# Mamba selective-scan block with parallel gated FFN on layer-normalised rows

A Trainium2 kernel in raw Bass, and a series of changes to it. Each change is traced through the code, then its result is given.

Each engine has one hand-written instruction stream and loops over the NB batch rows with `Fori` (SyncE writes the first and last ones out); one pass has 32 steps, four channel tiles times eight pairs of states. At each step VectorE forms `drive` in one of two PSUM slots and runs the scan into a four-slot ring `h`, ScalarE makes `decay`, GpSimd multiplies `h` by `Cs`, and TensorE sums the states into `yT`. The layer norms, FFN, projections and B/C spreading of this and the neighbouring rows are slotted between these steps through two shared PSUM banks, each counted by a `filled` and a `drained` semaphore. SyncE loads `X`, spills the FFN sum in `RES` to `out`, reloads it and stores the finished row. Ordering, including reuse of a buffer within one engine, comes from explicit semaphore waits, several of them preloaded by start-up memsets.

## The inputs

The reference program's inputs, by name, type and shape:

~~~text
L0_attn_x: float32 [32, 512, 256]
L0_attn_ln_g: float32 [256]
L0_attn_ln_b: float32 [256]
L0_attn_W_in: float32 [256, 1024]
L0_attn_conv_w: float32 [512, 1, 4]
L0_attn_conv_b: float32 [512]
L0_attn_W_xp: float32 [512, 48]
L0_attn_W_dt: float32 [16, 512]
L0_attn_dt_bias: float32 [512]
L0_attn_A_log: float32 [512, 16]
L0_attn_D_skip: float32 [512]
L0_attn_W_out: float32 [512, 256]
L0_ffn_w_gate: int32 [768, 256]
L0_ffn_w_up: int32 [768, 256]
L0_ffn_w_down: int32 [256, 768]
~~~

## The kernel

This version passes the check below.

~~~python
from contextlib import ExitStack
import concourse.bass as bass
from concourse import mybir
ALU = mybir.AluOpType
ACT = mybir.ActivationFunctionType
F32 = mybir.dt.float32
BF16 = mybir.dt.bfloat16
I32 = mybir.dt.int32
P = 128
EPS = 1e-5
QUANT = 1.0 / 127.0
SMALL = 0.02
THIRD_ROOT = 3.0 ** -0.5
SLOT_FILLS = {
    0: [("SPREAD", 4)], 1: [("SPREAD", 5)], 2: [("SPREAD", 6)], 3: [("SPREAD", 7), ("TURN", 3)],
    4: [("DT", 3)], 5: [("OUT", 0)], 6: [("OUT", 1), ("LN", 0), ("LN", 1)], 9: [("LN2", 0), ("LN2", 1)],
    10: [("GATE", 0), ("GATE", 1)], 11: [("GATE", 2), ("TURN", 0)], 12: [("GATE", 3), ("XI", 0)],
    13: [("GATE", 4)], 14: [("GATE", 5)], 15: [("XI", 1)], 16: [("XI", 2), ("Z", 0)],
    17: [("XI", 3)], 18: [("UP", 0), ("Z", 2)], 19: [("UP", 1), ("TURN", 1)], 20: [("UP", 2), ("Z", 3), ("Z", 1)],
    21: [("UP", 3)], 22: [("UP", 4)], 23: [("UP", 5), ("XP", 0)], 24: [("DOWN", 0)],
    25: [("DT", 0)], 26: [("DT", 1), ("DT", 2)], 27: [("DOWN", 1), ("TURN", 2)],
    28: [("SPREAD", 0)], 29: [("SPREAD", 1)], 30: [("SPREAD", 2)], 31: [("SPREAD", 3)],
}
ACT_SLOTS = {
    0: [("SPREAD", 0)], 1: [("SPREAD", 1), ("XC3", 0)], 2: [("SPREAD", 2)], 3: [("SPREAD", 3)],
    4: [("SPREAD", 4)], 5: [("SPREAD", 5)], 6: [("SPREAD", 6)], 7: [("SPREAD", 7), ("TURN", 3), ("ZCOPY", 0)],
    9: [("DT", 3)], 10: [("LN", 0), ("LN", 1)], 13: [("LN2", 0), ("LN2", 1)],
    14: [("GATE", 0)], 15: [("GATE", 1), ("GATE", 2), ("TURN", 0)], 16: [("GATE", 3), ("XI", 0)],
    17: [("GATE", 4)], 18: [("GATE", 5), ("FFNSILU", 0), ("XI", 1)], 20: [("XI", 2), ("Z", 0)], 21: [("XI", 3)],
    22: [("Z", 2), ("TURN", 1)], 24: [("Z", 3), ("Z", 1), ("SILU", 0)],
    27: [("XP", 0)], 28: [("MID", 0)], 29: [("LOW", 0), ("DT", 0)], 30: [("DT", 1)],
    31: [("DT", 2), ("TURN", 2)],
}
DVE_SLOTS = {
    1: [("STATS", 0)], 2: [("YGATE", 3)], 4: [("XN", 0)], 6: [("OUT", 0)], 7: [("OUT", 1)], 8: [("XN2", 0), ("DT", 3)],
    10: [("YGATE", 0)], 14: [("XI", 0)], 16: [("XI", 1)], 18: [("XI", 2), ("YGATE", 1), ("UP", 0)],
    19: [("XI", 3)], 20: [("UP", 1)], 21: [("UP", 2)], 22: [("UP", 3)], 23: [("UP", 4)],
    24: [("XP", 0), ("UP", 5)], 25: [("DOWN", 0), ("LOW", 0)],
    26: [("YGATE", 2), ("DT", 0)], 27: [("DT", 1)], 28: [("DOWN", 1), ("DT", 2)],
}
POOL_SLOTS = {1: [("RSTD", 0)], 4: [("RSTD", 1)], 5: [("SUM", 0)]}
def kernel_body(
    nc: bass.Bass, x: bass.AP, ln_g: bass.AP, ln_b: bass.AP, w_in: bass.AP, conv_w: bass.AP,
    conv_b: bass.AP, w_xp: bass.AP, w_dt: bass.AP, dt_bias: bass.AP, a_log: bass.AP, d_skip: bass.AP,
    w_out: bass.AP, w_gate: bass.AP, w_up: bass.AP, w_down: bass.AP, ident: bass.AP, pick: bass.AP,
    out: bass.AP,
):
    NB, L, D = x.shape
    DI = w_out.shape[0]
    N = a_log.shape[-1]
    R = w_dt.shape[0]
    K = conv_w.shape[-1]
    HID = w_gate.shape[-1]
    TT, KD, CT, HT = L // P, D // P, DI // P, HID // P
    PAIRS = N // 2
    STEPS = CT * PAIRS
    RING = 4
    AHEAD = 4
    assert L == 512 and 3 * 2 * N + R <= P and STEPS % RING == 0
    order = []
    for s in range(STEPS):
        for name, i in SLOT_FILLS.get(s, []):
            order += [("SPREAD", 4 * i + j) for j in range(4)] if name == "SPREAD" else [(name, i)]
    stage_names = ("LN", "LN2", "GATE", "XI", "Z", "UP", "XP", "DOWN", "DT", "SPREAD")
    def opening(name, i):
        return name in stage_names and (name, i) != ("DT", CT - 1) and not (name == "SPREAD" and i >= 4 * AHEAD)
    first_order = [f for f in order if opening(*f)]
    closing_order = [("TURN", CT - 1), ("OUT", 0), ("OUT", 1)]
    def places(fills, last_bank):
        banks = [(last_bank - (len(fills) - 1 - n)) % 2 for n in range(len(fills))]
        at, used = {}, [0, 0]
        for f, bank in zip(fills, banks):
            used[bank] += 1
            at[f] = (bank, used[bank])
        return at, used
    in_pass, per_pass = places(order, 0)
    in_first, per_first = places(first_order, 0)
    in_closing, _ = places(closing_order, 0)
    ctx = ExitStack()
    with ctx:
        def sb(name, shape, dt=F32):
            return ctx.enter_context(nc.sbuf_tensor(name, shape, dt))
        def ps(name, shape):
            return ctx.enter_context(nc.psum_tensor(name, shape, F32))
        def sem(name):
            return ctx.enter_context(nc.semaphore(name))
        W_in = sb("W_in", [P, KD, 2 * DI])
        W_out = sb("W_out", [P, CT, D])
        W_g = sb("W_g", [P, KD, HID])
        W_u = sb("W_u", [P, KD, HID])
        W_d = sb("W_d", [P, HT, D])
        W_x = sb("W_x", [P, CT, 3 * 2 * N + R])
        W_t = sb("W_t", [R, DI])
        eye = sb("eye", [P, P])
        choose = sb("choose", [3 * 2 * N, 2 * N], BF16)
        gain = sb("gain", [P, KD])
        shift = sb("shift", [P, KD])
        taps = sb("taps", [P, CT, K])
        conv_bias = sb("conv_bias", [P, CT])
        step_bias = sb("step_bias", [P, CT])
        skip = sb("skip", [P, CT])
        negA = sb("negA", [P, CT, N])
        c_eps = sb("c_eps", [P, 2 * TT])
        spare = sb("spare", [P, 1])
        c_bias = sb("c_bias", [P, 3])
        X = sb("X", [P, TT, D])
        XN = sb("XN", [P, TT, D])
        XNT = sb("XNT", [P, KD, L])
        XHT = sb("XHT", [P, KD, L])
        stats = sb("stats", [P, TT, 6])
        moments = sb("moments", [P, TT, 2])
        rstd = sb("rstd", [P, 2, TT])
        HG = sb("HG", [P, HT, L])
        RES = sb("RES", [P, TT, D])
        CPRE = sb("CPRE", [P, CT, L])
        XC = sb("XC", [P, CT, L])
        DELTA = sb("DELTA", [P, CT, L])
        Z = sb("Z", [P, CT, TT * P])
        pieces = sb("pieces", [3 * 2 * N, L], BF16)
        Bs = sb("Bs", [P, N, L])
        Cs = sb("Cs", [P, N, L])
        YGT = sb("YGT", [P, CT, L])
        decay = sb("decay", [P, RING, 2, L])
        h = sb("h", [P, RING, 2, L])
        turnbuf = sb("turnbuf", [P, L])
        Zlate = XN[:, :, :].rearrange("p a b -> p (a b)").rearrange("p (c f) -> p c f", c=2)
        rest = XNT[:, 0, :]
        dt_in = XNT[0:R, 1, :]
        mid_low = XNT[64:64 + 2 * N, 1, 0:L // 2].bitcast(BF16)
        t_e, t_l, t_u = CPRE[:, 0, :], CPRE[:, 1, :], CPRE[:, 2, :]
        late_u = CPRE[:, CT - 1, :]
        general = [ps("general0", [P, L]), ps("general1", [P, L])]
        yT = ps("yT", [P, TT * P])
        du = ps("du", [P, 1, L])
        drive = ps("drive", [P, 2, 2, L])
        filled = [sem("filled0"), sem("filled1")]
        drained = [sem("drained0"), sem("drained1")]
        weights_in = sem("weights_in")
        ints_in = sem("ints_in")
        ints_made = sem("ints_made")
        a_made = sem("a_made")
        x_in = sem("x_in")
        consts_made = sem("consts_made")
        stats_seen = sem("stats_seen")
        moments_made = sem("moments_made")
        pow_step = sem("pow_step")
        rstd_made = sem("rstd_made")
        xn_made = sem("xn_made")
        xh_made = sem("xh_made")
        sum_made = sem("sum_made")
        silu_gate_made = sem("silu_gate_made")
        conv_step = sem("conv_step")
        conv_scaled = sem("conv_scaled")
        u_made = sem("u_made")
        u_moved = sem("u_moved")
        z_silu_made = sem("z_silu_made")
        z_made = sem("z_made")
        high_made = sem("high_made")
        mid_made = sem("mid_made")
        rest_made = sem("rest_made")
        pieces_made = sem("pieces_made")
        softplus_step = sem("softplus_step")
        softplus_parts = sem("softplus_parts")
        delta_step = sem("delta_step")
        delta_made = sem("delta_made")
        du_made = sem("du_made")
        skip_made = sem("skip_made")
        decay_made = sem("decay_made")
        drive_made = sem("drive_made")
        scanned = sem("scanned")
        weighted = sem("weighted")
        summed = sem("summed")
        gated = sem("gated")
        spilled = sem("spilled")
        reloaded = sem("reloaded")
        stored = sem("stored")
        x_v = x.rearrange("b (t p) d -> b p t d", p=P)
        out_v = out.rearrange("b (t p) d -> b p t d", p=P)
        def at_fill(when, name, i):
            b, late = when
            if b is None:
                return in_first[name, i]
            if isinstance(b, str):
                bank, n = in_closing[name, i]
                return bank, per_first[bank] + NB * per_pass[bank] + n
            bank, n = in_pass[name, i]
            base = per_first[bank] + n - (per_pass[bank] if late else 0)
            assert base > 0 and (not late or in_first[name, i] == (bank, base))
            return bank, per_pass[bank] * b + base
        def wait_filled(eng, when, name, i):
            bank, n = at_fill(when, name, i)
            eng.wait_ge(filled[bank], n)
            return general[bank], drained[bank]
        def wait_drained(eng, when, name, i):
            bank, n = at_fill(when, name, i)
            eng.wait_ge(drained[bank], n)
        def wait_all_drained(eng, when, name, which):
            latest = {}
            for i in which:
                bank, n = (in_closing if isinstance(when[0], str) else in_pass)[name, i]
                if bank not in latest or n > latest[bank][0]:
                    latest[bank] = (n, i)
            for n, i in latest.values():
                wait_drained(eng, when, name, i)
        block = ctx.enter_context(nc.Block())
        @block.sync
        def _(sp):
            sp.dma_start(HG[:, 0:3, :].bitcast(I32).rearrange("p a b -> p (a b)").rearrange("p (k n) -> p k n", k=KD),
                         w_gate.rearrange("(k p) n -> p k n", p=P)).then_inc(ints_in, 16)
            sp.dma_start(HG[:, 3:6, :].bitcast(I32).rearrange("p a b -> p (a b)").rearrange("p (k n) -> p k n", k=KD),
                         w_up.rearrange("(k p) n -> p k n", p=P)).then_inc(ints_in, 16)
            sp.dma_start(CPRE[:, 0:3, :].bitcast(I32).rearrange("p a b -> p (a b)").rearrange("p (k n) -> p k n", k=HT),
                         w_down.rearrange("(k p) n -> p k n", p=P)).then_inc(ints_in, 16)
            sp.dma_start(X[:, :, :], x_v[0]).then_inc(x_in, 16)
            sp.dma_start(eye[:, :], ident).then_inc(weights_in, 16)
            sp.dma_start(W_in[:, :, :], w_in.rearrange("(k p) n -> p k n", p=P)).then_inc(weights_in, 16)
            sp.dma_start(W_out[:, :, :], w_out.rearrange("(k p) n -> p k n", p=P)).then_inc(weights_in, 16)
            sp.dma_start(W_x[:, :, :], w_xp.rearrange("(k p) n -> p k n", p=P)).then_inc(weights_in, 16)
            sp.dma_start(W_t[:, :], w_dt).then_inc(weights_in, 16)
            sp.dma_start(choose[:, :], pick).then_inc(weights_in, 16)
            for tile, vector in ((gain, ln_g), (shift, ln_b), (conv_bias, conv_b), (step_bias, dt_bias), (skip, d_skip)):
                sp.dma_start(tile[:, :], vector).then_inc(weights_in, 16)
            sp.dma_start(taps[:, :, :], conv_w).then_inc(weights_in, 16)
            sp.dma_start(negA[:, :, :], a_log).then_inc(weights_in, 16)
            def spill(when, row):
                wait_all_drained(sp, when, "DOWN", range(2))
                sp.dma_start(out_v[row], RES[:, :, :]).then_inc(spilled, 16)
            def load_x(row):
                sp.dma_start(X[:, :, :], x_v[row]).then_inc(x_in, 16)
            def finish(when, b, row):
                sp.wait_ge(spilled, 16 * b)
                sp.dma_start(RES[:, :, :], out_v[row]).then_inc(reloaded, 16)
                wait_all_drained(sp, when, "OUT", range(2))
                sp.dma_start(out_v[row], RES[:, :, :]).then_inc(stored, 16)
            spill((None, 0), 0)
            load_x(1)
            spill((0, 0), 1)
            load_x(2)
            with sp.Fori(1, NB - 2) as b:
                finish((b, 0), b + 1, b - 1)
                spill((b, 0), b + 1)
                load_x(b + 2)
            finish((NB - 2, 0), NB - 1, NB - 3)
            spill((NB - 2, 0), NB - 1)
            load_x(NB - 1)
            finish((NB - 1, 0), NB, NB - 2)
            wait_all_drained(sp, (NB - 1, 0), "DOWN", range(2))
            finish(("end", 0), NB, NB - 1)
            sp.wait_ge(stored, 16 * NB)
        @block.tensor
        def _(pe):
            def open_bank(when, name, i):
                bank, n = at_fill(when, name, i)
                if not (when[0] is None and n == 1):
                    pe.wait_ge(drained[bank], n - 1)
                return general[bank], filled[bank]
            def turned(when, name, i, k):
                pe.wait_ge(xn_made if name == "LN" else xh_made, k + 1)
                bank, done = open_bank(when, name, i)
                for t in range(TT):
                    last = pe.transpose(bank[:, t * P:(t + 1) * P], XN[:, t, i * P:(i + 1) * P], eye[:, :])
                last.then_inc(done, 1)
            def product(when, name, i, weight, moving, tiles):
                bank, done = open_bank(when, name, i)
                for c in range(tiles):
                    w = weight(c)
                    last = pe.matmul(bank[0:w.shape[-1], :], w, moving(c), start=(c == 0), stop=(c == tiles - 1))
                last.then_inc(done, 1)
            def stage(when, name, i, k):
                if name in ("LN", "LN2"):
                    turned(when, name, i, k)
                elif name == "GATE":
                    if i == 0:
                        wait_all_drained(pe, when, "LN", range(KD))
                    product(when, name, i, lambda c: W_g[:, c, i * P:(i + 1) * P], lambda c: XNT[:, c, :], KD)
                elif name == "UP":
                    product(when, name, i, lambda c: W_u[:, c, i * P:(i + 1) * P], lambda c: XNT[:, c, :], KD)
                elif name == "XI":
                    if i == 0:
                        wait_all_drained(pe, when, "LN2", range(KD))
                    product(when, name, i, lambda c: W_in[:, c, i * P:(i + 1) * P], lambda c: XHT[:, c, :], KD)
                elif name == "Z":
                    bank, done = open_bank(when, name, i)
                    for t in range(TT):
                        for c in range(KD):
                            last = pe.matmul(bank[:, t * P:(t + 1) * P], XHT[:, c, t * P:(t + 1) * P],
                                             W_in[:, c, DI + i * P:DI + (i + 1) * P],
                                             start=(c == 0), stop=(c == KD - 1))
                    last.then_inc(done, 1)
                elif name == "XP":
                    pe.wait_ge(u_made, k + 1)
                    product(when, name, 0, lambda c: W_x[:, c, :],
                            lambda c: late_u if c == CT - 1 else XC[:, c, :], CT)
                elif name == "DOWN":
                    wait_all_drained(pe, when, "UP", range(HT))
                    bank, done = open_bank(when, name, i)
                    for t in range(2):
                        for c in range(HT):
                            last = pe.matmul(bank[:, t * D:(t + 1) * D], HG[:, c, (2 * i + t) * P:(2 * i + t + 1) * P],
                                             W_d[:, c, :], start=(c == 0), stop=(c == HT - 1))
                    last.then_inc(done, 1)
                elif name == "DT":
                    pe.wait_ge(high_made, k + 1)
                    product(when, name, i, lambda c: W_t[:, i * P:(i + 1) * P], lambda c: dt_in, 1)
            def spread(when, k, i):
                pe.wait_ge(pieces_made, k + 1)
                for j, row in enumerate((2 * i, 2 * i + 1, N + 2 * i, N + 2 * i + 1)):
                    bank, done = open_bank(when, "SPREAD", 4 * i + j)
                    pe.matmul(bank[:, :], choose[:, row:row + 1].to_broadcast([3 * 2 * N, P]), pieces[:, :],
                              start=True, stop=True).then_inc(done, 1)
            def turn_back(when, i, count):
                pe.wait_ge(gated, count)
                bank, done = open_bank(when, "TURN", i)
                for t in range(TT):
                    last = pe.transpose(bank[:, t * P:(t + 1) * P], turnbuf[:, t * P:(t + 1) * P], eye[:, :])
                last.then_inc(done, 1)
            def project(when, i):
                wait_drained(pe, when, "TURN", CT - 1)
                bank, done = open_bank(when, "OUT", i)
                for t in range(2):
                    for c in range(CT):
                        last = pe.matmul(bank[:, t * D:(t + 1) * D], YGT[:, c, (2 * i + t) * P:(2 * i + t + 1) * P],
                                         W_out[:, c, :], start=(c == 0), stop=(c == CT - 1))
                last.then_inc(done, 1)
            def add_step(b, s):
                tile, pair = divmod(s, PAIRS)
                pe.wait_ge(weighted, PAIRS + STEPS * b + s + 1)
                if pair == 0:
                    pe.wait_ge(gated, CT * b + tile + 1)
                if pair == PAIRS - 1:
                    pe.wait_ge(skip_made, CT * b + tile + 1)
                    for t in range(TT):
                        pe.matmul(yT[:, t * P:(t + 1) * P], turnbuf[:, t * P:(t + 1) * P], eye[:, :],
                                  is_transpose=True, start=False, stop=False, skip_group_check=True)
                for j in range(2):
                    for t in range(TT):
                        last = pe.matmul(yT[:, t * P:(t + 1) * P], h[:, s % RING, j, t * P:(t + 1) * P], eye[:, :],
                                         is_transpose=True, start=(pair == 0 and j == 0 and t == 0),
                                         stop=(pair == PAIRS - 1 and j == 1), skip_group_check=True)
                last.then_inc(summed, 1)
            pe.wait_ge(weights_in, 16 * 13)
            pe.wait_ge(ints_made, 3)
            pe.wait_ge(consts_made, 2)
            for name, i in first_order:
                if name != "SPREAD":
                    stage((None, 0), name, i, 0)
                elif i % 4 == 0:
                    spread((None, 0), 0, i // 4)
            with pe.Fori(0, NB) as b:
                for s in range(STEPS):
                    for name, i in SLOT_FILLS.get(s, []):
                        if name == "SPREAD":
                            spread((b, 0), b + 1 if i < AHEAD else b, i)
                        elif name == "TURN":
                            turn_back((b, 0), i, CT * b + (1 if i == CT - 1 else i + 2))
                        elif name == "OUT":
                            project((b, 0), i)
                        else:
                            stage((b, 0), name, i, b if (name, i) == ("DT", CT - 1) else b + 1)
                    add_step(b, s)
            turn_back(("end", 0), CT - 1, CT * NB + 1)
            project(("end", 0), 0)
            project(("end", 0), 1)
        @block.scalar
        def _(act):
            def copy_out(when, name, i, target):
                bank, done = wait_filled(act, when, name, i)
                nc.scalar.activation(target, bank[:, :], ACT.Copy).then_inc(done, 1)
            def stage(when, name, i, k, first=False):
                if name == "LN":
                    copy_out(when, name, i, XNT[:, i, :])
                elif name == "LN2":
                    bank, done = wait_filled(act, when, name, i)
                    nc.scalar.activation(XHT[:, i, :], bank[:, :], ACT.Identity, bias=shift[:, i:i + 1],
                                         scale=gain[:, i:i + 1]).then_inc(done, 1)
                elif name == "GATE":
                    copy_out(when, name, i, HG[:, i, :])
                elif name == "FFNSILU":
                    wait_all_drained(act, when, "GATE", range(HT))
                    nc.scalar.activation(HG[:, :, :], HG[:, :, :], ACT.Silu).then_inc(silu_gate_made, 1)
                elif name == "XI":
                    if not first:
                        act.wait_ge(delta_made, CT * k)
                    bank, _ = wait_filled(act, when, name, i)
                    nc.scalar.activation(CPRE[:, i, :], bank[:, :], ACT.Identity, bias=conv_bias[:, i:i + 1],
                                         scale=taps[:, i, K - 1:K]).then_inc(conv_scaled, 1)
                elif name == "Z":
                    if i < 2 and not first:
                        act.wait_ge(gated, CT * (k - 1) + i + 2)
                    copy_out(when, name, i, Z[:, i, :] if i < 2 else Zlate[:, i - 2, :])
                elif name == "SILU":
                    wait_all_drained(act, when, "XI", range(CT))
                    if not first:
                        act.wait_ge(skip_made, CT * k - 1)
                    nc.scalar.activation(XC[:, 0:CT - 1, :], CPRE[:, 0:CT - 1, :], ACT.Silu)
                    nc.scalar.activation(late_u, late_u, ACT.Silu).then_inc(u_made, 1)
                    wait_all_drained(act, when, "Z", range(CT))
                    nc.scalar.activation(Z[:, 0:2, :], Z[:, 0:2, :], ACT.Silu)
                    nc.scalar.activation(Zlate, Zlate, ACT.Silu).then_inc(z_silu_made, 1)
                elif name == "XP":
                    bank, _ = wait_filled(act, when, name, 0)
                    nc.scalar.activation(pieces[:, :], bank[0:3 * 2 * N, :], ACT.Copy)
                    nc.scalar.activation(dt_in, bank[3 * 2 * N:3 * 2 * N + R, :], ACT.Copy).then_inc(high_made, 1)
                elif name == "MID":
                    wait_drained(act, when, "XP", 0)
                    nc.scalar.activation(pieces[32:64, :], rest[32:64, :], ACT.Copy)
                    nc.scalar.activation(mid_low, rest[64:96, :], ACT.Copy).then_inc(mid_made, 1)
                elif name == "LOW":
                    act.wait_ge(rest_made, k + 1)
                    nc.scalar.activation(pieces[64:96, :], rest[64:96, :], ACT.Copy).then_inc(pieces_made, 1)
                elif name == "DT":
                    if not (first and i == 0):
                        act.wait_ge(delta_made, CT * k + i)
                    act.wait_ge(u_made, k + 1)
                    if not first:
                        act.wait_ge(decay_made, STEPS * (k - 1) + PAIRS * (i + 1))
                    bank, done = wait_filled(act, when, name, i)
                    nc.scalar.activation(t_e, bank[:, :], ACT.Abs, bias=step_bias[:, i:i + 1]).then_inc(softplus_step, 1)
                    nc.scalar.activation(DELTA[:, i, :], bank[:, :], ACT.Relu, bias=step_bias[:, i:i + 1]).then_inc(done, 1)
                    n = 3 * (CT * k + i)
                    act.wait_ge(softplus_step, n + 1)
                    nc.scalar.activation(t_e, t_e, ACT.Exp, scale=-1.0).then_inc(softplus_step, 1)
                    act.wait_ge(softplus_step, n + 2)
                    nc.scalar.activation(t_u, t_e, ACT.Square, bias=c_bias[:, 0:1], scale=THIRD_ROOT)
                    nc.scalar.activation(t_l, t_e, ACT.Relu, bias=c_bias[:, 1:2]).then_inc(softplus_step, 1)
                    act.wait_ge(softplus_step, n + 3)
                    nc.scalar.activation(t_l, t_l, ACT.Ln, bias=c_bias[:, 2:3]).then_inc(softplus_parts, 1)
            def spread(when, k, i):
                act.wait_ge(drive_made, STEPS * k + i + 1)
                bank, done = wait_filled(act, when, "SPREAD", 4 * i)
                nc.scalar.activation(Bs[:, 2 * i, :], bank[:, :], ACT.Copy).then_inc(done, 1)
                bank, done = wait_filled(act, when, "SPREAD", 4 * i + 1)
                nc.scalar.activation(Bs[:, 2 * i + 1, :], bank[:, :], ACT.Copy).then_inc(done, 1)
                act.wait_ge(weighted, STEPS * k + i + 1)
                bank, done = wait_filled(act, when, "SPREAD", 4 * i + 2)
                nc.scalar.activation(Cs[:, 2 * i, :], bank[:, :], ACT.Copy).then_inc(done, 1)
                bank, done = wait_filled(act, when, "SPREAD", 4 * i + 3)
                nc.scalar.activation(Cs[:, 2 * i + 1, :], bank[:, :], ACT.Copy).then_inc(done, 1)
            def decays(b, s):
                tile, pair = divmod(s, PAIRS)
                if pair == 0:
                    act.wait_ge(delta_made, CT * b + tile + 1)
                act.wait_ge(scanned, STEPS * b + s + 1)
                for j in range(2):
                    n = 2 * pair + j
                    last = nc.scalar.activation(decay[:, s % RING, j, 1:L], DELTA[:, tile, 1:L], ACT.Exp,
                                                scale=negA[:, tile, n:n + 1])
                last.then_inc(decay_made, 1)
            act.wait_ge(weights_in, 16 * 13)
            nc.scalar.activation(negA[:, :, :], negA[:, :, :], ACT.Exp).then_inc(a_made, 1)
            act.wait_ge(a_made, 1)
            nc.scalar.activation(negA[:, :, :], negA[:, :, :], ACT.Copy, scale=-1.0).then_inc(a_made, 1)
            act.wait_ge(a_made, 2)
            act.wait_ge(consts_made, 2)
            act.wait_ge(ints_made, 3)
            for name, i in first_order:
                if name == "UP" and i == 0:
                    stage((None, 0), "FFNSILU", 0, 0, True)
                if name == "XP":
                    stage((None, 0), "SILU", 0, 0, True)
                if name not in ("UP", "DOWN", "SPREAD"):
                    stage((None, 0), name, i, 0, True)
                if name == "XP":
                    stage((None, 0), "MID", 0, 0, True)
                    stage((None, 0), "LOW", 0, 0, True)
            with act.Fori(0, NB) as b:
                for s in range(STEPS):
                    for name, i in ACT_SLOTS.get(s, []):
                        if name == "SPREAD":
                            spread((b, 1) if i < AHEAD else (b, 0), b, i)
                    decays(b, s)
                    for name, i in ACT_SLOTS.get(s, []):
                        if name == "XC3":
                            act.wait_ge(u_made, b + 1)
                            act.wait_ge(skip_made, CT * b)
                            nc.scalar.activation(XC[:, CT - 1, :], late_u, ACT.Copy).then_inc(u_moved, 1)
                        elif name == "ZCOPY":
                            act.wait_ge(z_silu_made, b + 1)
                            act.wait_ge(gated, CT * b + 1)
                            nc.scalar.activation(Z[:, 2:4, :], Zlate, ACT.Copy).then_inc(z_made, 1)
                        elif name == "TURN":
                            copy_out((b, 0), "TURN", i, YGT[:, i, :])
                        elif name != "SPREAD":
                            stage((b, 0), name, i, b if (name, i) == ("DT", CT - 1) else b + 1)
            for i in range(AHEAD):
                spread((NB, 1), NB, i)
            copy_out(("end", 0), "TURN", CT - 1, YGT[:, CT - 1, :])
        @block.vector
        def _(dve):
            def stage(when, name, i, k, first=False):
                if name == "STATS":
                    dve.wait_ge(x_in, 16 * k + 16)
                    for t in range(TT):
                        last = nc.vector.bn_stats(stats[:, t, :], X[:, t, :])
                    last.then_inc(stats_seen, 1)
                    dve.wait_ge(stats_seen, 2 * k + 1)
                    nc.vector.memset(spare[:, :], 0.0)
                    for t in range(TT):
                        last = nc.vector.bn_aggr(moments[:, t, :], stats[:, t, :])
                    last.then_inc(moments_made, 1)
                elif name == "XN":
                    if not first:
                        dve.wait_ge(z_made, k)
                    dve.wait_ge(rstd_made, 2 * k + 1)
                    for t in range(TT):
                        last = nc.vector.tensor_scalar(XN[:, t, :], X[:, t, :], moments[:, t, 0:1], rstd[:, 0, t:t + 1],
                                                       ALU.subtract, ALU.mult)
                    last.then_inc(xn_made, 1)
                    dve.wait_ge(xn_made, k + 1)
                    for t in range(TT):
                        last = nc.vector.bn_stats(stats[:, t, :], XN[:, t, :])
                    last.then_inc(stats_seen, 1)
                    dve.wait_ge(stats_seen, 2 * k + 2)
                    nc.vector.memset(spare[:, :], 0.0)
                    for t in range(TT):
                        last = nc.vector.bn_aggr(moments[:, t, :], stats[:, t, :])
                    last.then_inc(moments_made, 1)
                elif name == "XN2":
                    dve.wait_ge(rstd_made, 2 * k + 2)
                    dve.wait_ge(sum_made, k + 1)
                    bank, n = at_fill(when, "LN", KD - 1)
                    dve.wait_ge(filled[bank], n)
                    for t in range(TT):
                        last = nc.vector.tensor_scalar(XN[:, t, :], XN[:, t, :], moments[:, t, 0:1], rstd[:, 1, t:t + 1],
                                                       ALU.subtract, ALU.mult)
                    last.then_inc(xh_made, 1)
                elif name == "XI":
                    bank, done = wait_filled(dve, when, name, i)
                    dve.wait_ge(conv_scaled, CT * k + i + 1)
                    for j in range(1, K):
                        if j > 1:
                            dve.wait_ge(conv_step, 2 * (CT * k + i) + j - 1)
                        nc.vector.scalar_tensor_tensor(
                            out=CPRE[:, i, j:L], in0=bank[:, 0:L - j], scalar=taps[:, i, K - 1 - j:K - j],
                            in1=CPRE[:, i, j:L], op0=ALU.mult, op1=ALU.add,
                        ).then_inc(done if j == K - 1 else conv_step, 1)
                elif name == "UP":
                    if i == 0:
                        dve.wait_ge(silu_gate_made, k + 1)
                    bank, done = wait_filled(dve, when, name, i)
                    nc.vector.tensor_tensor(HG[:, i, :], bank[:, :], HG[:, i, :], ALU.mult).then_inc(done, 1)
                elif name == "DOWN":
                    if i == 0:
                        dve.wait_ge(sum_made, k + 1)
                        if not first:
                            dve.wait_ge(stored, 16 * (k - 1))
                    bank, done = wait_filled(dve, when, name, i)
                    nc.vector.tensor_tensor(
                        RES[:, 2 * i:2 * i + 2, :].rearrange("p t d -> p (t d)"), bank[:, :],
                        X[:, 2 * i:2 * i + 2, :].rearrange("p t d -> p (t d)"), ALU.add).then_inc(done, 1)
                elif name == "XP":
                    dve.wait_ge(high_made, k + 1)
                    bank, done = wait_filled(dve, when, name, 0)
                    nc.vector.tensor_tensor(rest[0:96, :], bank[0:96, :], pieces[:, :], ALU.subtract).then_inc(done, 1)
                elif name == "LOW":
                    dve.wait_ge(mid_made, k + 1)
                    nc.vector.tensor_tensor(rest[64:96, :], rest[64:96, :], mid_low, ALU.subtract).then_inc(rest_made, 1)
                elif name == "DT":
                    n = CT * k + i
                    dve.wait_ge(softplus_parts, n + 1)
                    nc.vector.scalar_tensor_tensor(out=t_u, in0=t_u, scalar=13.0 / 16.0, in1=t_e,
                                                   op0=ALU.add, op1=ALU.mult).then_inc(delta_step, 1)
                    dve.wait_ge(delta_step, 2 * n + 1)
                    nc.vector.tensor_tensor(t_u, t_u, t_l, ALU.min).then_inc(delta_step, 1)
                    dve.wait_ge(delta_step, 2 * n + 2)
                    nc.vector.tensor_tensor(DELTA[:, i, :], DELTA[:, i, :], t_u, ALU.add).then_inc(delta_made, 1)
            def gate_y(i, summed_count, z_count):
                dve.wait_ge(summed, summed_count)
                dve.wait_ge(z_made, z_count)
                nc.vector.tensor_tensor(turnbuf[:, :], yT[:, :], Z[:, i, :], ALU.mult).then_inc(gated, 1)
            def finish(when, b, i):
                if i == 0:
                    dve.wait_ge(spilled, 16 * min(b + 1, NB) if isinstance(when[0], str) else 16 * b + 16)
                    dve.wait_ge(reloaded, 16 * b)
                bank, done = wait_filled(dve, when, "OUT", i)
                res = RES[:, 2 * i:2 * i + 2, :].rearrange("p t d -> p (t d)")
                nc.vector.tensor_tensor(res, bank[:, :], res, ALU.add).then_inc(done, 1)
            def start_tile(b, tile):
                dve.wait_ge(delta_made, CT * b + tile + 1)
                dve.wait_ge(u_moved, b + 1)
                dve.wait_ge(drive_made, STEPS * b + PAIRS * (tile + 1))
                nc.vector.tensor_tensor(du[:, 0, :], DELTA[:, tile, :], XC[:, tile, :], ALU.mult).then_inc(du_made, 1)
            def drives(b, s):
                tile, pair = divmod(s, PAIRS)
                if pair == 0:
                    start_tile(b, tile)
                    dve.wait_ge(du_made, CT * b + tile + 1)
                if tile == 0:
                    for j in (0, 1):
                        wait_drained(dve, (b, 1) if pair < AHEAD else (b, 0), "SPREAD", 4 * pair + j)
                dve.wait_ge(scanned, RING + STEPS * b + s - 1)
                nc.vector.tensor_tensor(drive[:, s % 2, :, :], du[:, :, :].to_broadcast([P, 2, L]),
                                        Bs[:, 2 * pair:2 * pair + 2, :], ALU.mult).then_inc(drive_made, 1)
            def scan(b, s):
                dve.wait_ge(drive_made, PAIRS + STEPS * b + s + 1)
                dve.wait_ge(decay_made, STEPS * b + s + 1)
                dve.wait_ge(summed, STEPS * b + s + 1)
                nc.vector.tensor_tensor_scan(
                    h[:, s % RING, :, :].rearrange("p a b -> p (a b)"),
                    decay[:, s % RING, :, :].rearrange("p a b -> p (a b)"),
                    drive[:, s % 2, :, :].rearrange("p a b -> p (a b)"), 0.0, ALU.mult, ALU.add).then_inc(scanned, 1)
            nc.vector.memset(decay[:, :, :, 0:1], 0.0).then_inc(scanned, RING)
            nc.vector.memset(c_bias[:, 0:1], -0.75 * THIRD_ROOT)
            nc.vector.memset(c_bias[:, 1:2], -SMALL)
            nc.vector.memset(c_bias[:, 2:3], 1.0 + SMALL).then_inc(consts_made, 1)
            nc.vector.memset(yT[:, :], 0.0).then_inc(summed, RING)
            nc.vector.memset(Z[:, CT - 1, :], 0.0).then_inc(drive_made, PAIRS)
            dve.wait_ge(ints_in, 48)
            for source, weight in ((HG[:, 0:3, :], W_g), (HG[:, 3:6, :], W_u), (CPRE[:, 0:3, :], W_d)):
                nc.vector.tensor_scalar(weight[:, :, :].rearrange("p k n -> p (k n)"),
                                        source.bitcast(I32).rearrange("p a b -> p (a b)"),
                                        QUANT, None, ALU.mult).then_inc(ints_made, 1)
            stage((None, 0), "STATS", 0, 0, True)
            stage((None, 0), "XN", 0, 0, True)
            stage((None, 0), "XN2", 0, 0, True)
            for name, i in first_order:
                if name in ("XI", "UP", "DOWN", "XP", "DT"):
                    stage((None, 0), name, i, 0, True)
                if name == "XP":
                    stage((None, 0), "LOW", 0, 0, True)
            with dve.Fori(0, NB) as b:
                drives(b, 0)
                for s in range(STEPS):
                    tile, pair = divmod(s, PAIRS)
                    if s + 1 < STEPS:
                        drives(b, s + 1)
                    scan(b, s)
                    for name, i in DVE_SLOTS.get(s, []):
                        if name == "YGATE":
                            before = i == CT - 1
                            gate_y(i, RING + STEPS * b + (0 if before else PAIRS * (i + 1)), b if before else b + 1)
                        elif name == "OUT":
                            finish((b, 0), b, i)
                        else:
                            stage((b, 0), name, i, b if (name, i) == ("DT", CT - 1) else b + 1)
                    if pair == 4:
                        bank, n = at_fill((b, 0), "TURN", (tile - 1) % CT)
                        dve.wait_ge(filled[bank], n)
                        nc.vector.tensor_scalar(turnbuf[:, :], XC[:, tile, :], skip[:, tile:tile + 1], None,
                                                ALU.mult).then_inc(skip_made, 1)
            gate_y(CT - 1, RING + STEPS * NB, NB)
            finish(("end", 0), NB, 0)
            finish(("end", 0), NB, 1)
        @block.gpsimd
        def _(pool):
            def stage(name, i, k):
                if name == "RSTD":
                    pool.wait_ge(moments_made, 2 * k + i + 1)
                    nc.gpsimd.tensor_tensor(rstd[:, i, :], moments[:, :, 1], c_eps[:, TT:2 * TT], ALU.add).then_inc(pow_step, 1)
                    pool.wait_ge(pow_step, 2 * k + i + 1)
                    nc.gpsimd.tensor_tensor(rstd[:, i, :], rstd[:, i, :], c_eps[:, 0:TT], ALU.pow).then_inc(rstd_made, 1)
                else:
                    pool.wait_ge(xn_made, k + 1)
                    nc.gpsimd.tensor_tensor(X[:, :, :], X[:, :, :], XN[:, :, :], ALU.add).then_inc(sum_made, 1)
            def weigh(b, s):
                pair = s % PAIRS
                pool.wait_ge(scanned, RING + STEPS * b + s + 1)
                if s < PAIRS:
                    for j in (2, 3):
                        wait_drained(pool, (b, 1) if pair < AHEAD else (b, 0), "SPREAD", 4 * pair + j)
                hs = h[:, s % RING, :, :]
                nc.gpsimd.tensor_tensor(hs, hs, Cs[:, 2 * pair:2 * pair + 2, :], ALU.mult).then_inc(weighted, 1)
            nc.gpsimd.memset(c_eps[:, TT:2 * TT], EPS)
            nc.gpsimd.memset(c_eps[:, 0:TT], -0.5).then_inc(weighted, PAIRS)
            nc.gpsimd.memset(YGT[:, 0:CT - 1, :], 0.0).then_inc(consts_made, 1)
            pool.wait_ge(weighted, PAIRS)
            stage("RSTD", 0, 0)
            stage("RSTD", 1, 0)
            stage("SUM", 0, 0)
            with pool.Fori(0, NB) as b:
                for s in range(STEPS):
                    weigh(b, s)
                    for name, i in POOL_SLOTS.get(s, []):
                        stage(name, i, b + 1)
def _laid_out(i):
    import numpy as np
    def columns(v):
        return np.ascontiguousarray(np.asarray(v).reshape(-1, P).T)
    def tiles(m):
        return np.ascontiguousarray(np.asarray(m).reshape(-1, P, m.shape[-1]).transpose(1, 0, 2))
    w_xp = np.asarray(i["L0_attn_W_xp"])
    rank = i["L0_attn_W_dt"].shape[0]
    w_bc, w_low = w_xp[:, rank:], w_xp[:, :rank]
    n2 = w_bc.shape[1]
    pick = np.tile(np.eye(n2), (3, 1)).astype(_bf16())
    return {
        "x": np.asarray(i["L0_attn_x"]),
        "ln_g": columns(i["L0_attn_ln_g"]),
        "ln_b": columns(i["L0_attn_ln_b"]),
        "w_in": np.asarray(i["L0_attn_W_in"]),
        "conv_w": tiles(np.asarray(i["L0_attn_conv_w"])[:, 0, :]),
        "conv_b": columns(i["L0_attn_conv_b"]),
        "w_xp": np.concatenate([w_bc, w_bc, w_bc, w_low], axis=1),
        "w_dt": np.asarray(i["L0_attn_W_dt"]),
        "dt_bias": columns(i["L0_attn_dt_bias"]),
        "a_log": tiles(np.asarray(i["L0_attn_A_log"])),
        "d_skip": columns(i["L0_attn_D_skip"]),
        "w_out": np.asarray(i["L0_attn_W_out"]),
        "w_gate": np.ascontiguousarray(np.asarray(i["L0_ffn_w_gate"]).T),
        "w_up": np.ascontiguousarray(np.asarray(i["L0_ffn_w_up"]).T),
        "w_down": np.ascontiguousarray(np.asarray(i["L0_ffn_w_down"]).T),
        "ident": np.eye(P, dtype=np.float32),
        "pick": pick,
    }
def _bf16():
    import ml_dtypes
    return ml_dtypes.bfloat16
def kernel(**inputs):
    import numpy as _np
    import concourse.bacc as _bacc
    from concourse.bass_utils import run_bass_kernel_spmd as _run
    nc = _bacc.Bacc("TRN2", target_bir_lowering=False, num_devices=1)
    arrays, args = {}, []
    for name, a in _laid_out(inputs).items():
        arrays[f"in_{name}"] = a
        args.append(nc.dram_tensor(f"in_{name}", a.shape, mybir.dt.from_np(a.dtype), kind="ExternalInput").ap())
    shape = arrays["in_x"].shape
    args.append(nc.dram_tensor("out_dram", shape, F32, kind="ExternalOutput").ap())
    kernel_body(nc, *args)
    r = _run(nc, [arrays], core_ids=[0])
    return r.results[0]["out_dram"]
~~~

## The check

Each version is built for the chip and then run in the instruction-level simulator with its race detector on. The run must end, and the outputs must be finite and agree with the reference within bounds. A version can fail by a data race (a PSUM bank conflict among them), a semaphore race, a deadlock, NaN or inf, wrong values, a read of memory that it has not written, or a refusal by the build. The simulator fills memory that was never written with NaN and refuses most reads of bytes that still belong to an earlier tile.

## Change 1, to the kernel above

~~~diff
--- before.py
+++ after.py
@@ -100,8 +100,7 @@
         step_bias = sb("step_bias", [P, CT])
         skip = sb("skip", [P, CT])
         negA = sb("negA", [P, CT, N])
-        c_eps = sb("c_eps", [P, 2 * TT])
-        spare = sb("spare", [P, 1])
+        c_eps = sb("c_eps", [P, 8])
         c_bias = sb("c_bias", [P, 3])
         X = sb("X", [P, TT, D])
         XN = sb("XN", [P, TT, D])
@@ -482,8 +481,6 @@
                             copy_out((b, 0), "TURN", i, YGT[:, i, :])
                         elif name != "SPREAD":
                             stage((b, 0), name, i, b if (name, i) == ("DT", CT - 1) else b + 1)
-            for i in range(AHEAD):
-                spread((NB, 1), NB, i)
             copy_out(("end", 0), "TURN", CT - 1, YGT[:, CT - 1, :])
         @block.vector
         def _(dve):
@@ -494,7 +491,6 @@
                         last = nc.vector.bn_stats(stats[:, t, :], X[:, t, :])
                     last.then_inc(stats_seen, 1)
                     dve.wait_ge(stats_seen, 2 * k + 1)
-                    nc.vector.memset(spare[:, :], 0.0)
                     for t in range(TT):
                         last = nc.vector.bn_aggr(moments[:, t, :], stats[:, t, :])
                     last.then_inc(moments_made, 1)
@@ -511,7 +507,6 @@
                         last = nc.vector.bn_stats(stats[:, t, :], XN[:, t, :])
                     last.then_inc(stats_seen, 1)
                     dve.wait_ge(stats_seen, 2 * k + 2)
-                    nc.vector.memset(spare[:, :], 0.0)
                     for t in range(TT):
                         last = nc.vector.bn_aggr(moments[:, t, :], stats[:, t, :])
                     last.then_inc(moments_made, 1)
@@ -578,7 +573,6 @@
             def start_tile(b, tile):
                 dve.wait_ge(delta_made, CT * b + tile + 1)
                 dve.wait_ge(u_moved, b + 1)
-                dve.wait_ge(drive_made, STEPS * b + PAIRS * (tile + 1))
                 nc.vector.tensor_tensor(du[:, 0, :], DELTA[:, tile, :], XC[:, tile, :], ALU.mult).then_inc(du_made, 1)
             def drives(b, s):
                 tile, pair = divmod(s, PAIRS)
@@ -588,7 +582,6 @@
                 if tile == 0:
                     for j in (0, 1):
                         wait_drained(dve, (b, 1) if pair < AHEAD else (b, 0), "SPREAD", 4 * pair + j)
-                dve.wait_ge(scanned, RING + STEPS * b + s - 1)
                 nc.vector.tensor_tensor(drive[:, s % 2, :, :], du[:, :, :].to_broadcast([P, 2, L]),
                                         Bs[:, 2 * pair:2 * pair + 2, :], ALU.mult).then_inc(drive_made, 1)
             def scan(b, s):
@@ -646,7 +639,7 @@
             def stage(name, i, k):
                 if name == "RSTD":
                     pool.wait_ge(moments_made, 2 * k + i + 1)
-                    nc.gpsimd.tensor_tensor(rstd[:, i, :], moments[:, :, 1], c_eps[:, TT:2 * TT], ALU.add).then_inc(pow_step, 1)
+                    nc.gpsimd.tensor_scalar(rstd[:, i, :], moments[:, :, 1], EPS, None, ALU.add).then_inc(pow_step, 1)
                     pool.wait_ge(pow_step, 2 * k + i + 1)
                     nc.gpsimd.tensor_tensor(rstd[:, i, :], rstd[:, i, :], c_eps[:, 0:TT], ALU.pow).then_inc(rstd_made, 1)
                 else:
@@ -660,8 +653,7 @@
                         wait_drained(pool, (b, 1) if pair < AHEAD else (b, 0), "SPREAD", 4 * pair + j)
                 hs = h[:, s % RING, :, :]
                 nc.gpsimd.tensor_tensor(hs, hs, Cs[:, 2 * pair:2 * pair + 2, :], ALU.mult).then_inc(weighted, 1)
-            nc.gpsimd.memset(c_eps[:, TT:2 * TT], EPS)
-            nc.gpsimd.memset(c_eps[:, 0:TT], -0.5).then_inc(weighted, PAIRS)
+            nc.gpsimd.memset(c_eps[:, :], -0.5).then_inc(weighted, PAIRS)
             nc.gpsimd.memset(YGT[:, 0:CT - 1, :], 0.0).then_inc(consts_made, 1)
             pool.wait_ge(weighted, PAIRS)
             stage("RSTD", 0, 0)
~~~

It drops the closing SPREAD copies after the ScalarE loop, the `drive_made` wait in `start_tile`, the `scanned` wait in `drives` and the `spare` memsets, and adds EPS as an immediate. Two things are to be checked: whether every bank fill the last pass issues is still counted in `drained`, and whether `du` and `drive` are rewritten only after their earlier readers have finished.

In the last pass TensorE still runs slots 28 to 31, where `spread((b, 0), b + 1 if i < AHEAD else b, i)` issues 4 × 4 = 16 fills for a following pass. Only the dropped copies drained them. Successive fills alternate between two banks, so `("SPREAD", 2)` waits for the drain of `("SPREAD", 0)` and TensorE stops at slot 28. That deadlock lies at the end of the last pass.

`drive` has two slots, chosen by `s % 2`. VectorE issues `drives(b, 0)`, `drives(b, 1)`, `scan(b, 0)`, `drives(b, 2)`: the scan reads slot 0 and the last multiply rewrites it. In pass 0 that multiply waits only on `drained` for SPREAD 8 and 9. The ScalarE work ahead of those copies needs `drive_made` 3, `weighted` 2 and `scanned` 2, all met by preloads of 8, 8 and 4.

The Trainium skill's "VectorE: DVE Perf Modes" lets an unheld instruction start before the pipe empties, so nothing shows the scan's read finished. `du` loses its guard too, first at step 8. The write of `drive` at step 2 of pass 0 comes before both other faults and is a data race.

Verdict: it fails with a data race.

Result: the version failed with a data race.

~~~text
RaceCondition: Single-core race (core 0)
WRITE(drive) without proper synchronization with prior op READ(drive) which is DVE instruction #68, but this WRITE is only synchronized with DVE instructions through #66.
Prior Instruction I-1998 : DVE TensorScalarPtr wait:S[summed]>=R[DVE_tmp_1994] out=[dt.float32@h_set:[[4096, 128], [1, 1024]]] in=[dt.float32@decay_set:[[4096, 128], [1, 1024]], 0, dt.float32@drive_set:[[2048, 128], [1, 1024]]] op0=AluOpType.mult reverse0=False op1=AluOpType.add reverse1=False apply_transpose=False is_tensor_scalar_addr=False is_scalar_tensor_tensor=True is_tensor_tensor_scan=True negate_second_output=False  update:S[scanned]++1
[cut]
~~~

## Change 2, to the kernel above

~~~diff
--- before.py
+++ after.py
@@ -494,7 +494,6 @@
                         last = nc.vector.bn_stats(stats[:, t, :], X[:, t, :])
                     last.then_inc(stats_seen, 1)
                     dve.wait_ge(stats_seen, 2 * k + 1)
-                    nc.vector.memset(spare[:, :], 0.0)
                     for t in range(TT):
                         last = nc.vector.bn_aggr(moments[:, t, :], stats[:, t, :])
                     last.then_inc(moments_made, 1)
@@ -511,7 +510,6 @@
                         last = nc.vector.bn_stats(stats[:, t, :], XN[:, t, :])
                     last.then_inc(stats_seen, 1)
                     dve.wait_ge(stats_seen, 2 * k + 2)
-                    nc.vector.memset(spare[:, :], 0.0)
                     for t in range(TT):
                         last = nc.vector.bn_aggr(moments[:, t, :], stats[:, t, :])
                     last.then_inc(moments_made, 1)
~~~

It removes the two memsets of `spare` that stood between `bn_stats` and `bn_aggr` in the STATS and XN stages. Two things are to be checked: whether the `stats_seen` wait alone makes every `bn_stats` write to `stats` visible to `bn_aggr`, and whether `moments` is rewritten in XN only after its earlier readers have finished.

Four `bn_stats` write `stats`, and `last.then_inc(stats_seen, 1)` sits on the fourth. Row k's STATS stage supplies increment 2k + 1 and its XN stage increment 2k + 2, exactly the counts in `dve.wait_ge(stats_seen, 2 * k + 1)` and `dve.wait_ge(stats_seen, 2 * k + 2)`. The VectorE queue is strict FIFO, so the fourth stands behind the other three. The Trainium skill's "VectorE: DVE Perf Modes" lists a semaphore and an intervening op as separate cures for a stale same-engine read; the wait alone suffices. No line reads `spare`.

`moments` as STATS left it has two readers before XN's `bn_aggr`. GpSimd's RSTD 0 add reads it and raises `pow_step`; the pow waits for that and then raises `rstd_made` to 2k + 1, which XN waits for before its `tensor_scalar`. XN's four `tensor_scalar` read it, the fourth raises `xn_made`, and `dve.wait_ge(xn_made, k + 1)` stands before XN's own `bn_stats` and `bn_aggr`. Both readers are finished when `bn_aggr` rewrites `moments`.

Verdict: it passes the check.

Result: the version passed the check.

## Change 3, to the kernel above

~~~diff
--- before.py
+++ after.py
@@ -605,6 +605,9 @@
             nc.vector.memset(c_bias[:, 2:3], 1.0 + SMALL).then_inc(consts_made, 1)
             nc.vector.memset(yT[:, :], 0.0).then_inc(summed, RING)
             nc.vector.memset(Z[:, CT - 1, :], 0.0).then_inc(drive_made, PAIRS)
+            nc.vector.memset(spare[:, 1:2], 0.0).then_inc(decay_made, 1)
+            nc.vector.memset(spare[:, 2:3], 0.0).then_inc(reloaded, 16)
+            nc.vector.memset(spare[:, 3:4], 0.0).then_inc(stored, 16)
             dve.wait_ge(ints_in, 48)
             for source, weight in ((HG[:, 0:3, :], W_g), (HG[:, 3:6, :], W_u), (CPRE[:, 0:3, :], W_d)):
                 nc.vector.tensor_scalar(weight[:, :, :].rearrange("p k n -> p (k n)"),
@@ -682,7 +685,7 @@
     rank = i["L0_attn_W_dt"].shape[0]
     w_bc, w_low = w_xp[:, rank:], w_xp[:, :rank]
     n2 = w_bc.shape[1]
-    pick = np.tile(np.eye(n2), (3, 1)).astype(_bf16())
+    pick = np.tile(np.eye(n2, dtype=np.float32), (3, 1))
     return {
         "x": np.asarray(i["L0_attn_x"]),
         "ln_g": columns(i["L0_attn_ln_g"]),
@@ -702,9 +705,6 @@
         "ident": np.eye(P, dtype=np.float32),
         "pick": pick,
     }
-def _bf16():
-    import ml_dtypes
-    return ml_dtypes.bfloat16
 def kernel(**inputs):
     import numpy as _np
     import concourse.bacc as _bacc
~~~

It adds three start-up memsets on slices of `spare` that increment `decay_made`, `reloaded` and `stored`, and builds `pick` in float32. Two things are to be checked: whether the added memsets stay inside `spare` and leave each wait on those semaphores standing for finished work, and whether the sync-queue DMA into `choose` has source and destination of one dtype.

`spare` is `sb("spare", [P, 1])`, so it has column 0 only, while the three memsets name columns 1, 2 and 3. Their increments also count work that nobody did: `decay_made` starts at 1, which meets the first scan's wait of 1 before any `Exp` into `decay`, and `sp.wait_ge(stored, 16 * NB)` would pass with one store outstanding. The first place is therefore broken, inside the vector body.

`choose` is declared `BF16`. `pick` is now built by `np.eye(n2, dtype=np.float32)`, and `kernel` declares each input with `mybir.dt.from_np(a.dtype)`, so the DRAM source is float32. `sp.dma_start(choose[:, :], pick)` thus goes from 4-byte to 2-byte elements, which is a cast. The Trainium skill's "DMA: Bandwidth & Descriptors" ties a cast to DMAs issued from GpSimd and says this is enforced at build time; the sync queue is HWDGE.

The `@block.sync` body stands before `@block.vector`, so the build meets this DMA ahead of the three memsets and refuses the kernel there.

Verdict: the build refuses it.

Result: the version was refused by the build.

~~~text
ValueError: only gpsimd can initiate dmas that cast (dtypes that differ, or float32r to float32r), but attempted to cast in_=AP(tensor=DRamTensorHandle(name='in_pick', shape=VecI64([96, 32]), dtype=dt.float32, base_partition=0, manual_sbuf_range=None, manual_base_name=None, donated_from=None), offset=0, ap=[[32, 96], [1, 32]], const_val=None, runtime_checks=(), dep_tracking_offset=None) to out=AP(tensor=SBTensorHandle(name='choose', shape=VecI64([96, 32]), dtype=dt.bfloat16, base_partition=0, manual_sbuf_range=None, manual_base_name=None, donated_from=None), offset=0, ap=[[32, 96], [1, 32]], const_val=None, runtime_checks=(), dep_tracking_offset=None)
  line 719, in kernel: kernel_body(nc, *args)
  line 206, in kernel_body: @block.sync
  line 220, in _: sp.dma_start(choose[:, :], pick).then_inc(weights_in, 16)
~~~

## Change 4, to the kernel above

~~~diff
--- before.py
+++ after.py
@@ -646,7 +646,7 @@
             def stage(name, i, k):
                 if name == "RSTD":
                     pool.wait_ge(moments_made, 2 * k + i + 1)
-                    nc.gpsimd.tensor_tensor(rstd[:, i, :], moments[:, :, 1], c_eps[:, TT:2 * TT], ALU.add).then_inc(pow_step, 1)
+                    nc.gpsimd.tensor_scalar(rstd[:, i, :], moments[:, :, 1], EPS, None, ALU.add).then_inc(pow_step, 1)
                     pool.wait_ge(pow_step, 2 * k + i + 1)
                     nc.gpsimd.tensor_tensor(rstd[:, i, :], rstd[:, i, :], c_eps[:, 0:TT], ALU.pow).then_inc(rstd_made, 1)
                 else:
@@ -660,8 +660,7 @@
                         wait_drained(pool, (b, 1) if pair < AHEAD else (b, 0), "SPREAD", 4 * pair + j)
                 hs = h[:, s % RING, :, :]
                 nc.gpsimd.tensor_tensor(hs, hs, Cs[:, 2 * pair:2 * pair + 2, :], ALU.mult).then_inc(weighted, 1)
-            nc.gpsimd.memset(c_eps[:, TT:2 * TT], EPS)
-            nc.gpsimd.memset(c_eps[:, 0:TT], -0.5).then_inc(weighted, PAIRS)
+            nc.gpsimd.memset(c_eps[:, :], -0.5).then_inc(weighted, PAIRS)
             nc.gpsimd.memset(YGT[:, 0:CT - 1, :], 0.0).then_inc(consts_made, 1)
             pool.wait_ge(weighted, PAIRS)
             stage("RSTD", 0, 0)
~~~

It adds EPS in the RSTD stage through a `tensor_scalar` immediate and fills all of `c_eps` with -0.5 in one memset. Two things are to be checked: whether the GpSimd `tensor_scalar` writes the same `moments[:, :, 1]` plus EPS into `rstd`, and whether the merged memset is finished before the `pow` reads `c_eps` and no reader still needs EPS there.

`moments[:, :, 1]` and `rstd[:, i, :]` are both 128 × 4 in SBUF, which GpSimd can reach. The old add took `c_eps[:, TT:2 * TT]`, four columns that each held EPS; the new call adds EPS as an immediate, in the form `QUANT, None, ALU.mult` already has in the weight conversion. `pool.wait_ge(moments_made, 2 * k + i + 1)` still precedes it. It carries the same single `pow_step` increment, number 2k + i + 1, which the pow waits for. Every element of `rstd` receives the same sum in the same order.

After the change the only reader of `c_eps` is the pow's `c_eps[:, 0:TT]`, which wants -0.5; columns 4 to 7 have no reader. The merged memset covers all eight columns and raises `weighted` by `PAIRS`, 8. Before the loop no other line raises `weighted`, so `pool.wait_ge(weighted, PAIRS)`, which stands ahead of the first RSTD, is met only by the finished memset. The Trainium skill's "GPSIMD Engine Reference" asks for such a wait where a Pool instruction reads what a different core wrote in the preceding one. The preload of 8 that the other `weighted` waits count on is unchanged.

Verdict: it passes the check.

Result: the version passed the check.

## Change 5, on top of change 4

~~~diff
--- before.py
+++ after.py
@@ -100,8 +100,7 @@
         step_bias = sb("step_bias", [P, CT])
         skip = sb("skip", [P, CT])
         negA = sb("negA", [P, CT, N])
-        c_eps = sb("c_eps", [P, 2 * TT])
-        spare = sb("spare", [P, 1])
+        c_eps = sb("c_eps", [P, 8])
         c_bias = sb("c_bias", [P, 3])
         X = sb("X", [P, TT, D])
         XN = sb("XN", [P, TT, D])
@@ -180,7 +179,7 @@
             b, late = when
             if b is None:
                 return in_first[name, i]
-            if isinstance(b, str):
+            if b == "end":
                 bank, n = in_closing[name, i]
                 return bank, per_first[bank] + NB * per_pass[bank] + n
             bank, n = in_pass[name, i]
@@ -494,7 +493,6 @@
                         last = nc.vector.bn_stats(stats[:, t, :], X[:, t, :])
                     last.then_inc(stats_seen, 1)
                     dve.wait_ge(stats_seen, 2 * k + 1)
-                    nc.vector.memset(spare[:, :], 0.0)
                     for t in range(TT):
                         last = nc.vector.bn_aggr(moments[:, t, :], stats[:, t, :])
                     last.then_inc(moments_made, 1)
@@ -511,7 +509,6 @@
                         last = nc.vector.bn_stats(stats[:, t, :], XN[:, t, :])
                     last.then_inc(stats_seen, 1)
                     dve.wait_ge(stats_seen, 2 * k + 2)
-                    nc.vector.memset(spare[:, :], 0.0)
                     for t in range(TT):
                         last = nc.vector.bn_aggr(moments[:, t, :], stats[:, t, :])
                     last.then_inc(moments_made, 1)
~~~

It sizes `c_eps` as a literal 8, removes `spare` and its memsets, and has `at_fill` recognise the closing case by `b == "end"`. Two things are to be checked: whether that comparison is a plain false for every `b` that `Fori` supplies to `at_fill`, and whether the `stats_seen` waits alone order `bn_stats` before `bn_aggr`.

The sync body first reaches `at_fill` with None, which returns at `if b is None:`, then with the integer 0 from `spill((0, 0), 1)`, where comparing with a string is an ordinary false. Next comes `with sp.Fori(1, NB - 2) as b:`. Its body is traced once for all trips, so `b` is a symbolic loop value, and `16 * b` and `per_pass[bank] * b + base` are expressions lowered to register operations. `==` on such a value is that value's own operator, a register comparison with an integer, and "end" has no register form. The version it starts from asked `isinstance(b, str)`, which calls no operator of `b`. `finish((b, 0), b + 1, b - 1)` passes through `wait_all_drained` and `wait_drained` to the new line, and the comparison cannot be built.

Each group of four `bn_stats` raises `stats_seen` once, and the waits ask for 2k + 1 and 2k + 2, the exact counts, so a semaphore still orders `bn_aggr`. `c_eps` keeps 2 × 4 = 8 columns. Those edits hold, but the build is refused at `if b == "end":`.

Verdict: the build refuses it.

Result: the version was refused by the build.

~~~text
AssertionError: assertion failed: val.is_instance_of::<PyInt>()
  line 232, in finish: wait_all_drained(sp, when, "OUT", range(2))
  line 203, in wait_all_drained: wait_drained(eng, when, name, i)
  line 194, in wait_drained: bank, n = at_fill(when, name, i)
  line 182, in at_fill: if b == "end":
~~~

## Change 6, on top of change 4

~~~diff
--- before.py
+++ after.py
@@ -100,8 +100,7 @@
         step_bias = sb("step_bias", [P, CT])
         skip = sb("skip", [P, CT])
         negA = sb("negA", [P, CT, N])
-        c_eps = sb("c_eps", [P, 2 * TT])
-        spare = sb("spare", [P, 1])
+        c_eps = sb("c_eps", [P, 8])
         c_bias = sb("c_bias", [P, 3])
         X = sb("X", [P, TT, D])
         XN = sb("XN", [P, TT, D])
@@ -197,7 +196,7 @@
         def wait_all_drained(eng, when, name, which):
             latest = {}
             for i in which:
-                bank, n = (in_closing if isinstance(when[0], str) else in_pass)[name, i]
+                bank, n = (in_closing if when[0] == "end" else in_pass)[name, i]
                 if bank not in latest or n > latest[bank][0]:
                     latest[bank] = (n, i)
             for n, i in latest.values():
@@ -494,7 +493,6 @@
                         last = nc.vector.bn_stats(stats[:, t, :], X[:, t, :])
                     last.then_inc(stats_seen, 1)
                     dve.wait_ge(stats_seen, 2 * k + 1)
-                    nc.vector.memset(spare[:, :], 0.0)
                     for t in range(TT):
                         last = nc.vector.bn_aggr(moments[:, t, :], stats[:, t, :])
                     last.then_inc(moments_made, 1)
@@ -511,7 +509,6 @@
                         last = nc.vector.bn_stats(stats[:, t, :], XN[:, t, :])
                     last.then_inc(stats_seen, 1)
                     dve.wait_ge(stats_seen, 2 * k + 2)
-                    nc.vector.memset(spare[:, :], 0.0)
                     for t in range(TT):
                         last = nc.vector.bn_aggr(moments[:, t, :], stats[:, t, :])
                     last.then_inc(moments_made, 1)
~~~

It sizes `c_eps` as a literal 8, removes `spare` and its memsets, and has `wait_all_drained` choose its table by `when[0] == "end"`. Two things are to be checked: whether that comparison selects `in_pass` for every loop value `Fori` supplies to `wait_all_drained`, and whether the `stats_seen` waits alone order `bn_stats` before `bn_aggr`.

`wait_all_drained` is called first from `spill((None, 0), 0)` and then from `spill((0, 0), 1)`. There `when[0]` is None and the integer 0; both compare with "end" as an ordinary false and select `in_pass`. The third call comes inside `with sp.Fori(1, NB - 2) as b:`, where `finish((b, 0), b + 1, b - 1)` hands over `when[0]` as the loop value itself. That body is traced once for every trip, so `b` is symbolic: `16 * b` becomes a register operation. Its `==` likewise means a register comparison with an integer, which a string cannot take part in. `isinstance(when[0], str)` in the version it starts from looked only at the type. The comparison is not a plain false here, and the choice of table cannot be evaluated.

For the second place, the fourth `bn_stats` of each group raises `stats_seen`, to 2k + 1 in STATS and to 2k + 2 in XN, and the two waits ask for those values, so `bn_aggr` follows them. With TT = 4 the literal 8 equals `2 * TT`. The build stops in `wait_all_drained` while tracing the sync body.

Verdict: the build refuses it.

Result: the version was refused by the build.

~~~text
AssertionError: assertion failed: val.is_instance_of::<PyInt>()
  line 205, in kernel_body: @block.sync
  line 239, in _: finish((b, 0), b + 1, b - 1)
  line 232, in finish: wait_all_drained(sp, when, "OUT", range(2))
  line 199, in wait_all_drained: bank, n = (in_closing if when[0] == "end" else in_pass)[name, i]
~~~

## Change 7, to the kernel above

~~~diff
--- before.py
+++ after.py
@@ -578,7 +578,6 @@
             def start_tile(b, tile):
                 dve.wait_ge(delta_made, CT * b + tile + 1)
                 dve.wait_ge(u_moved, b + 1)
-                dve.wait_ge(drive_made, STEPS * b + PAIRS * (tile + 1))
                 nc.vector.tensor_tensor(du[:, 0, :], DELTA[:, tile, :], XC[:, tile, :], ALU.mult).then_inc(du_made, 1)
             def drives(b, s):
                 tile, pair = divmod(s, PAIRS)
~~~

It removes from `start_tile` the wait on `drive_made` that preceded the write of `du`. Two things are to be checked: whether the previous tile's last `drives` multiply has finished reading `du` before `start_tile` overwrites it, and whether the memset of `Z[:, CT - 1, :]` that opens `drive_made` is still complete before `gate_y` first reads it.

`du` is a single buffer, shared by the eight pairs of a tile. `drives(b, 7)`, the last multiply of tile 0, reads it; then come `scan(b, 6)` and the OUT stage of slot 6, and at s = 7 the call `drives(b, 8)` enters `start_tile(b, 1)`, which writes `du`. The removed line asked for `drive_made` of 32b + 16: in pass 0 that is 8 preloaded plus multiplies 0 to 7. The waits that remain name `delta_made` and `u_moved`, raised by other work. `scan(b, 6)` needs only multiplies 0 to 6, and of the scans `drives(b, 7)` itself waits for those through 5. The OUT stage's `filled` wait rests on TensorE's `add_step(b, 4)` and ScalarE's slot 7, which need scans through 4 and 3. Nothing covers multiply 7, and the Trainium skill's "VectorE: DVE Perf Modes" lets an unheld instruction start before the pipe empties.

The memset of `Z[:, CT - 1, :]` raises `drive_made` by 8. `gate_y` first reads it at step 2 of pass 0, after `scan(b, 0)` has waited for 9, which only the memset plus a multiply can reach. That place holds; the write of `du` races with its earlier read.

Verdict: it fails with a data race.

Result: the version failed with a data race.

~~~text
RaceCondition: Single-core race (core 0)
WRITE(du) without proper synchronization with prior op READ(du) which is DVE instruction #105, but this WRITE is only synchronized with DVE instructions through #104.
Prior Instruction I-2181 : DVE TensorTensor wait:S[scanned]>=R[DVE_tmp_2057] out=[dt.float32@drive_set+1024:[[2048, 128], [1, 1024]]] in=[dt.float32@du_set:[[512, 128], [0, 2], [1, 512]], dt.float32@Bs_set+7168:[[8192, 128], [1, 1024]]] op=AluOpType.mult  update:S[drive_made]++1
Current Instruction I-2202 : DVE TensorTensor wait:S[u_moved]>=R[DVE_tmp_2008] out=[dt.float32@du_set:[[512, 128], [1, 512]]] in=[dt.float32@DELTA_set+512:[[2048, 128], [1, 512]], dt.float32@XC_set+512:[[2048, 128], [1, 512]]] op=AluOpType.mult  update:S[du_made]++1
~~~
